# A change to a kernel

A Trainium2 kernel in raw Bass. Each change is traced through the code before it is run; then its result is given, and at the end why.

## The inputs

From the reference program:

~~~python
kernel_name = 'mk_gnn_resnorm_d2_gnn_r8_538fb1'
~~~

The reference program's inputs, by name, type and shape:

~~~text
x: float32 [6250, 64]
src: int32 [206250]
dst: int32 [206250]
edge_attr_64: float32 [206250, 64]
L0_gnn_W: float32 [128, 256]
L0_gnn_att: float32 [1, 4, 128]
L0_gnn_bias: float32 [64]
L0_gnn_bn_gamma: float32 [4]
L0_gnn_bn_beta: float32 [4]
L1_gnn_W1: float32 [64, 64]
L1_gnn_b1: float32 [64]
L1_gnn_W2: float32 [64, 64]
L1_gnn_b2: float32 [64]
~~~

## The kernel

This version passes the check below. Parts that the changes do not touch are left out, as marked.

~~~python
import concourse.bass as bass
from concourse import mybir
from contextlib import ExitStack
fp32 = mybir.dt.float32
bf16 = mybir.dt.bfloat16
i32 = mybir.dt.int32
ALU = mybir.AluOpType
ACT = mybir.ActivationFunctionType
AX = mybir.AxisListType
P = 128
D = 64
H = 4
C = H * D
K = 8
UT = 2
BU = 6
PRE = 3
BC = 7
GD = 8
GB = P // GD
GT = 3
REL = 12
WIN = 42
PARTS = 3
EARLY = 2
DOTS = 3
DOT = C + D + 2
LANE = C + D + 1
RW = DOT + DOTS
AHEAD = 4
NR_BUF = 4
GQ = GB // NR_BUF
CODE = 1024
TURN = 512
WIDE = 4
DEG = 4
EXACT = 256
RANGE = 60.0
fp16 = mybir.dt.float16
CAP_SP = 20.0
EXP_CAP = 4.0e8
BN_EPS = 1e-5
LN_EPS = 1e-5
class Sizes:
    def __init__(self, nodes, edges):
        self.N, self.E = nodes, edges
        self.NB = -(-nodes // (P * BC)) * BC
        self.HB = self.NB + 1
        self.NG = 2 * -(-edges // (2 * P * K))
        self.rem = edges - (self.NG - 1) * P * K
        assert self.rem > 0 and self.rem < P * K and self.rem % K
        units = (self.NG * P * K + self.HB * (P * UT - 1)) // (P * UT)
        self.NUD = (-(-units // BU) | 1) * BU
        self.TTD = self.NUD * UT
        self.UC = max(2, -(-self.NUD // P))
        first = self.NG // 2 // NR_BUF * NR_BUF
        self.groups = (first, self.NG - first)
        units = [(g * P * K + self.HB * (P * UT - 1)) // (P * UT) for g in self.groups]
# ... lines 59 to 63 left out
        self.GC = self.NB * GD
        self.NR = self.NB * GB
        assert self.GC + GD <= TURN and GQ * TURN <= 2048 and self.GC % WIDE == 0
# ... lines 67 to 77 left out
def rounds(eng, n, emit, start=0):
# ... lines 79 to 100 left out
def before(i, j, depth, width):
    return (j - depth, i + 1) if j >= depth else (j - depth + width, i)
# ... lines 103 to 110 left out
def gnn_kernel(nc, x, src, dst, ea, W, att, bias, gamma, beta, W1, b1, W2, b2, out):
# ... lines 112 to 119 left out
    def sb(ctx, name, shape, dt, side=None):
        return ctx.enter_context(nc.sbuf_tensor(own(name), shape, dt, side=side))
    def ps(ctx, name, shape, dt):
        return ctx.enter_context(nc.psum_tensor(own(name), shape, dt))
    def sem(ctx, name):
        if ctx not in stages:
            stages[ctx] = []
            ctx.callback(give_back, ctx)
        stages[ctx].append(nc.alloc_semaphore(own(name)))
        return stages[ctx][-1]
# ... lines 130 to 132 left out
    with top:
        m = {"x_in": x}
        m["rows"] = [nc.dram_tensor(f"rows{h}", (P * n, RW), fp32).ap() for h, n in enumerate(z.TTR)]
# ... lines 136 to 143 left out
        m["io128"] = sb(top, "io128", [P, P], fp32)
        m["io128b"] = sb(top, "io128b", [P, P], bf16)
# ... lines 146 to 151 left out
        m["W2d"] = sb(top, "W2d", [P, C], fp32)
# ... lines 153 to 163 left out
        with ExitStack() as lists:
            m["ioc"] = sb(lists, "ioc", [P, GQ, z.GC], fp16)
# ... lines 166 to 176 left out
        with ExitStack() as edge:
# ... lines 178 to 189 left out
            m["parts0"] = sb(top, "parts0", [P, NB, PARTS, D], bf16, side="right")
# ... lines 191 to 195 left out
            m["early"] = [sb(top, f"adj_early{j}", [P, NB, P], bf16, side="right") for j in range(EARLY)]
# ... lines 197 to 208 left out
def key_stage(nc, z, m, sb, ps, sem, x, src, dst):
    NB, HB, NG, T = z.NB, z.HB, z.NG, z.NG * K
    with ExitStack() as ctx:
# ... lines 212 to 298 left out
        assert tail_flat
        @block.sync
        def _(eng):
            eng.wait_ge(cleared, 4)
            rows = dst[0:rows_flat * T].rearrange("(p t) -> p t", t=T)
            tail = dst[rows_flat * T:z.E].rearrange("(o t) -> o t", o=1)
            eng.dma_start(flat[0:rows_flat, 0:T], rows).then_inc(flat_in, 16)
            eng.dma_start(flat[rows_flat:rows_flat + 1, 0:tail_flat], tail).then_inc(flat_in, 16)
            with nc.allow_non_contiguous_dma(reason="one number of each row"):
                eng.dma_start(flat[0:rows_flat - 1, T:T + 1], rows[1:rows_flat, 0:1]).then_inc(flat_in, 16)
# ... lines 309 to 347 left out
        def _(eng):
# ... lines 349 to 354 left out
            eng.iota(m["io128"][:, :], [[1, P]], base=0, channel_multiplier=0,
                     allow_small_or_imprecise_dtypes=True).then_inc(made, 1)
            eng.iota(m["io128b"][:, :], [[1, P]], base=0, channel_multiplier=0,
# ... lines 358 to 362 left out
            eng.iota(m["ioc"][:, :, :], [[TURN, GQ], [1, z.GC]], base=0, channel_multiplier=0,
# ... lines 364 to 370 left out
            eng.memset(blank[:, :, LANE:LANE + 1], 1.0).then_inc(blanked, 1)
# ... lines 372 to 375 left out
            for h in range(2):
                tail_rows = m["rows"][h].rearrange("(u p k) c -> p u (k c)", p=P, k=UT)
# ... lines 378 to 385 left out
        def _(eng):
            eng.wait_ge(made, 9)
            c = Count()
            eng.tensor_scalar(m["ident"][:, :], m["io128"][:, :], m["pidx"][:, 0:1], None,
                              ALU.is_equal).then_inc(v, c.up() and 1)
            eng.tensor_scalar(m["identb"][:, :], m["io128"][:, :], m["pidx"][:, 0:1], None,
                              ALU.is_equal).then_inc(v, c.up() and 1)
            eng.tensor_scalar(m["tri"][:, :], m["io128"][:, :], m["pidx"][:, 0:1], None,
# ... lines 394 to 404 left out
            eng.tensor_scalar(lean[:, :], m["io128"][:, 0:HB], -1.0, 0.5, ALU.mult, ALU.add).then_inc(leaning, 1)
# ... lines 406 to 415 left out
            eng.tensor_scalar(from8[:, :], m["io128"][:, 0:REL], base8[:, 0:1], 1.0, ALU.add,
# ... lines 417 to 528 left out
            for h in range(2):
                eng.tensor_scalar(gone[:, h, :], uni[0:1, h, :], 0.0, None, ALU.is_equal).then_inc(v, c.up() and 1)
                eng.tensor_scalar(spare[:, h, :], m["io128"][0:1, 0:HB], float(z.NUH[h] + 1), None,
# ... lines 532 to 634 left out
            with eng.Fori(1, NG // 2 - 1) as i:
                counts(i)
            counts(NG // 2 - 1, last=True)
            eng.wait_ge(oh_used[1], NG // 2)
            eng.sem_inc(counted, 1)
def spread_stage(nc, z, m, sb, ps, sem, ea, att):
    NB, HB, NG = z.NB, z.HB, z.NG
    PW = PARTS * WIN
    LO = C + D
    with ExitStack() as ctx:
        rows = [sb(ctx, f"rowS{s}", [P, K, RW], fp32) for s in range(NR_BUF)]
        idx = [sb(ctx, f"idx{s}", [P, K], i32) for s in range(NR_BUF)]
        oh = [sb(ctx, f"ohr{j}", [P, K + 1, HB], bf16) for j in range(2)]
        ranks = sb(ctx, "ranks", [P, K, HB], fp32)
        eaS = [sb(ctx, f"eaS{j}", [P, K, D], fp32) for j in range(2)]
        eaT = [sb(ctx, f"eaT{j}", [P, K // 2, P], fp32) for j in range(2)]
        low = [sb(ctx, f"low{j}", [P, K * P], bf16) for j in range(2)]
        ohT = [sb(ctx, f"ohT{j}", [P, P, K], bf16) for j in range(2)]
        win = [sb(ctx, f"win{j}", [P, C], bf16) for j in range(2)]
        lg = [sb(ctx, f"lgS{h}", [P, 2, 2 * C], fp32) for h in range(2)]
        att_row = sb(ctx, "att_row", [P, H, D], fp32)
        weighed = [sb(ctx, f"weighed{h}", [P, K // 2, DOTS, D], fp32) for h in range(2)]
        multiplied = sem(ctx, "multiplied")
        att_row_in = sem(ctx, "att_row_in")
        dotted = [sem(ctx, f"dotted{h}") for h in range(2)]
        pair = [sb(ctx, f"pairS{q}", [P, GT, 2, WIDE], fp16) for q in range(GQ)]
        one_s = [sb(ctx, f"one_s{r}", [P, GT, P], bf16) for r in range(2)]
        one_c = [sb(ctx, f"one_c{r}", [P, GT, z.GC], bf16) for r in range(2)]
        cnts = [sb(ctx, f"cnts{u}", [P, NB, GB, GD], bf16) for u in range(2)]
        turned = ps(ctx, "turnedS", [P, K // 2, P], fp32)
        pre = [ps(ctx, f"preS{h}", [P, 2, 2 * C], fp32) for h in range(2)]
        psr = ps(ctx, "psr", [P, 512], fp32)
        psa = [ps(ctx, f"psa{r}", [P, 512], fp32) for r in range(2)]
        cleared, v, begun = sem(ctx, "ohpad"), sem(ctx, "v_spread"), sem(ctx, "scatter_begun")
        ea_in = [sem(ctx, f"ea_in{j}") for j in range(2)]
        ea_kept = sem(ctx, "ea_kept")
        sent = [sem(ctx, f"sent{s}") for s in range(NR_BUF)]
        low_in = [sem(ctx, f"low_in{j}") for j in range(2)]
        win_in = [sem(ctx, f"win_in{j}") for j in range(2)]
        pair_in, cols_made, built, copied = ([sem(ctx, f"{n}{q}") for q in range(GQ)] for n in (
            "pair_in", "cols_made", "built", "copied"))
        oh_ready, ohT_made, ranked, summed, idx_ready, turned_ready, evacuated = (sem(ctx, n) for n in (
            "oh_ready", "ohT_made", "ranked", "summed", "idx_ready", "turned_ready", "evacuated"))
        pre_ready, exp_done, out_ready = ([sem(ctx, f"{n}S{h}") for h in range(2)] for n in (
            "pre_ready", "exp_done", "out_ready"))
        degm = sb(ctx, "degm", [P, DEG, P], fp32)
        deg_ready, deg_read, deg_kept = (sem(ctx, n) for n in ("deg_ready", "deg_read", "deg_kept"))
        stored = [sem(ctx, f"adj_stored{u}") for u in range(2)]
        filled = sem(ctx, "filled_second")
        cut = z.groups[0] // NR_BUF
        each = -(-HB // cut)
        fill_rows = [r.rearrange("(u p k) c -> p u (k c)", p=P, k=UT) for r in m["rows"]]
        block = ctx.enter_context(nc.Block())
        full, tail = z.rem // K, z.rem % K
        ea_g = ea[0:(NG - 1) * P * K, :].rearrange("(g p k) d -> g p k d", p=P, k=K)
        last = ea[(NG - 1) * P * K:z.E, :]
        low_g = m["dlow"].rearrange("p t -> (p t)").rearrange("(g o e) -> g o e", o=1, e=P * K)
        def step(b, s):
            return NR_BUF * b + s
        def later(b, s, d):
            return b + (s + d) // NR_BUF, (s + d) % NR_BUF
        def ea_landed(b, s):
            t = step(b, s)
            short = isinstance(t, int) and t == NG - 1 and full
            return (turns(b, s) + 1) * 16 + (16 if short else 0)
# ... lines 700 to 715 left out
        def _(eng):
# ... lines 717 to 771 left out
            eng.dma_start(att_row[:, :, :], att[:, :, D:2 * D].to_broadcast([P, H, D])).then_inc(att_row_in, 16)
# ... lines 773 to 778 left out
            assert each * cut == HB
# ... lines 780 to 783 left out
        def _(eng):
            def scatter(b, s, h=1):
# ... lines 786 to 788 left out
                for part in range(2):
                    eng.wait_ge(dotted[part], t + 1)
                    eng.sem_inc(begun, 1)
                    for k in range(part * K // 2, (part + 1) * K // 2):
                        eng.indirect_dma_start(
                            out=m["rows"][h], out_offset=bass.IndirectOffsetOnAxis(ap=idx[s][:, k:k + 1], axis=0),
                            in_=rows[s][:, k, :], in_offset=None).then_inc(sent[s], 16)
                    if part == 0 and exists(*later(b, s, 1)):
# ... lines 797 to 807 left out
        def _(eng):
# ... lines 809 to 824 left out
            def rank(b, s, h, between):
# ... lines 826 to 833 left out
                eng.tensor_copy(rows[s][:, :, LO:DOT], m["ends"][:, span(t * K, K), :])
                eng.wait_ge(ranked, t + 1)
                own(eng.tensor_tensor(
                    ranks[:, :, :], psr[:, 0:K * HB].rearrange("p (k h) -> p k h", h=HB),
                    m["base"][:, h, None, :].to_broadcast([P, K, HB]), ALU.add), 0)
                eng.tensor_tensor(m["base"][:, h, :], m["base"][:, h, :],
                                  psr[:, K * HB:(K + 1) * HB], ALU.add).then_inc(summed, 1)
                own(eng.tensor_tensor(ranks[:, :, :], ranks[:, :, :], oh[j][:, 0:K, :], ALU.mult), 1)
                assert count.n == steps
                with nc.allow_low_precision(reason="one whole number under 2**24 in each sum"):
                    eng.tensor_reduce(idx[s][:, :], ranks[:, :, :], AX.X, ALU.add).then_inc(idx_ready, 1)
            def columns(b, s, q):
                t = step(b, s)
                r = q % 2
                eng.wait_ge(pair_in[q], (t + 1) * 16)
                o, c = before(t, q, 2, GQ)
                wait(eng, built[o], c)
                shape = [P, GT, z.GC // WIDE, WIDE]
                eng.tensor_tensor(one_c[r][:, :, :].rearrange("p k (a w) -> p k a w", w=WIDE),
                                  m["ioc"][:, q, None, :].rearrange("p k (a w) -> p k a w", w=WIDE).to_broadcast(shape),
                                  pair[q][:, :, 1, None, :].to_broadcast(shape), ALU.is_equal)
            def lanes(b, s, q):
                r = q % 2
                shape = [P, GT, P // WIDE, WIDE]
                eng.tensor_tensor(one_s[r][:, :, :].rearrange("p k (a w) -> p k a w", w=WIDE),
                                  m["io128b"][:, None, :].rearrange("p k (a w) -> p k a w", w=WIDE).to_broadcast(shape),
                                  pair[q][:, :, 0, None, :].to_broadcast(shape), ALU.is_equal).then_inc(cols_made[q], 1)
            def adj(b, s, q):
                columns(b, s, q)
                lanes(b, s, q)
            def multiply(b, s, part):
                t = step(b, s)
                eng.wait_ge(out_ready[part], t + 1)
                wait(eng, dotted[part], t)
                n = K // 2
                eng.tensor_tensor(weighed[part][:, :, :, :].rearrange("p k n d -> p k (n d)"),
                                  rows[s][:, part * n:(part + 1) * n, 0:DOTS * D],
                                  att_row[:, None, 0:DOTS, :].rearrange("p k n d -> p k (n d)")
                                  .to_broadcast([P, n, DOTS * D]), ALU.mult).then_inc(multiplied, 1)
            def add_up(b, s, part):
                n = K // 2
                eng.wait_ge(multiplied, 2 * step(b, s) + part + 1)
                eng.tensor_reduce(rows[s][:, part * n:(part + 1) * n, DOT:DOT + DOTS], weighed[part][:, :, :, :], AX.X,
                                  ALU.add).then_inc(dotted[part], 1)
            def degrees(b):
                eng.wait_ge(deg_ready, b)
                eng.wait_ge(deg_kept, b)
                eng.tensor_tensor(degm[:, :, :], turned[:, :, :],
                                  m["ident"][:, None, :].to_broadcast([P, DEG, P]), ALU.mult).then_inc(deg_read, 1)
                eng.wait_ge(deg_read, b)
                eng.tensor_reduce(m["deg"][:, span(b - 1, 1)], degm[:, :, :].rearrange("p c l -> p (c l)"), AX.X,
                                  ALU.add).then_inc(deg_kept, 1)
            def body(b, s, h=1):
                nxt = later(b, s, 1)
                def between(k):
                    if dense(b):
                        (columns, lanes)[k](b, s, 1)
                rank(b, s, h, between)
                if closes(b, s):
                    degrees(b)
                if dense(b):
                    adj(b, s, 2)
                if exists(*nxt):
                    hots(*nxt)
                    windows(*nxt)
                if dense(b):
                    adj(b, s, 3)
                multiply(b, s, 0)
                if dense(nxt[0]):
                    columns(*nxt, 0)
                add_up(b, s, 0)
                multiply(b, s, 1)
                if dense(nxt[0]):
                    lanes(*nxt, 0)
                add_up(b, s, 1)
            def blocks(b, h):
                for s in range(NR_BUF):
                    body(b, s, h)
            for j in range(2):
                eng.memset(oh[j][:, K, :], 0.0).then_inc(cleared, 1)
            eng.memset(degm[:, :, :], 0.0).then_inc(deg_kept, 1)
            hots(0, 0)
            windows(0, 0)
            adj(0, 0, 0)
            eng.wait_ge(att_row_in, 16)
            by_half(eng, blocks)
            after(eng, body)
        @block.scalar
        def _(eng):
            def keep(b, s, q, u):
                t = step(b, s)
                r = q % 2
                if s == 0 and q == 0:
                    if isinstance(b, int):
                        wait(eng, stored[u], b // 2 * 16)
                    else:
                        eng.wait_ge(stored[u], (b - u) * 8)
                    wait(eng, deg_ready, b - 1)
                eng.wait_ge(built[q], t + 1)
                eng.activation(cnts[u][:, :, GQ * s + q, :], psa[r][:, 0:z.GC].rearrange("p (t d) -> p t d", d=GD),
                               ACT.Copy).then_inc(copied[q], 1)
            def softplus(b, s, h):
                t = step(b, s)
                eng.wait_ge(pre_ready[h], t + 1)
                wait(eng, out_ready[h], t)
                eng.activation(lg[h][:, :, :], pre[h][:, :, :], ACT.Exp,
                               accum_out=m["exps"][:, span(2 * t + h, 1)]).then_inc(exp_done[h], 1)
                eng.wait_ge(exp_done[h], t + 1)
                eng.activation(rows[s][:, 4 * h:4 * h + 4, 0:C].rearrange("p (a q) c -> p q a c", q=2),
                               lg[h][:, :, :].rearrange("p q (a c) -> p q a c", c=C), ACT.Ln,
                               bias=1.0).then_inc(out_ready[h], 1)
            def evacuate(b, s):
                t = step(b, s)
                eng.wait_ge(turned_ready, t + 1)
                wait(eng, pre_ready[1], t - 1)
                eng.activation(eaT[s % 2][:, :, :], turned[:, :, :], ACT.Copy).then_inc(evacuated, 1)
                wait(eng, sent[s], b * 16 * K)
                eng.wait_ge(ea_in[s % 2], ea_landed(b, s))
                eng.activation(rows[s][:, :, C:C + D], eaS[s % 2][:, :, :], ACT.Copy).then_inc(ea_kept, 1)
# ... lines 953 to 970 left out
            def one(b, u):
                for s in range(NR_BUF):
                    body(b, s, u)
            def two(i):
                for u in range(2):
                    one(2 * i + u, u)
# ... lines 977 to 979 left out
            if NB % 2:
                one(NB - 1, 0)
# ... lines 982 to 985 left out
        def _(eng):
# ... lines 987 to 1007 left out
            def product(b, s, h):
# ... lines 1009 to 1012 left out
                for a in range(2):
                    for q in range(2):
                        eng.matmul(pre[h][:, q, a * C:(a + 1) * C], eaT[j][q * D:(q + 1) * D, 2 * h + a, :],
                                   m["W2d"][q * D:(q + 1) * D, :], start=(a == 0), stop=False, skip_group_check=True)
                eng.wait_ge(ohT_made, t + 1)
                eng.wait_ge(win_in[j], (turns(b, s) + 1) * 16)
                for a in range(2):
                    for q in range(2):
                        mm = eng.matmul(pre[h][:, q, a * C:(a + 1) * C], ohT[j][0:PW, :, 4 * h + 2 * a + q],
# ... lines 1022 to 1033 left out
            def adj(b, s, q):
                t = step(b, s)
                r = q % 2
                o, c = before(t, q, 2, GQ)
                eng.wait_ge(cols_made[q], t + 1)
                wait(eng, copied[o], c)
                for k in range(GT):
                    mm = eng.matmul(psa[r][:, 0:z.GC], one_s[r][:, k, :], one_c[r][:, k, :], start=(k == 0),
# ... lines 1042 to 1061 left out
            def one(b, u):
                for s in range(NR_BUF):
                    body(b, s, u)
            def two(i):
                for u in range(2):
                    one(2 * i + u, u)
# ... lines 1068 to 1071 left out
            if NB % 2:
                one(NB - 1, 0)
            after(eng, body)
def sort_stage(nc, z, m, sb, ps, sem):
    HB, NG, T = z.HB, z.NG, z.NG * K
    n_sort = NG // 2
    with ExitStack() as ctx:
        rows = [sb(ctx, f"rowD{j}", [P, K, 2], fp32) for j in range(2)]
# ... lines 1080 to 1107 left out
        def _(eng):
# ... lines 1109 to 1111 left out
            def scatter(i):
                for j in range(2):
                    eng.wait_ge(idx_ready[j], i + 1)
                    eng.sem_inc(begun, 1)
                    for k in range(K):
                        eng.indirect_dma_start(
                            out=m["rows_d"], out_offset=bass.IndirectOffsetOnAxis(ap=idx[j][:, k:k + 1], axis=0),
                            in_=rows[j][:, k, :], in_offset=None).then_inc(sent[j], 16)
# ... lines 1120 to 1123 left out
        def _(eng):
            steps = 6
            def hots(i, j):
# ... lines 1127 to 1132 left out
                eng.tensor_tensor(
                    ohlo[j][:, :, :], m["io128b"][:, None, :].to_broadcast([P, K, P]),
                    lob[:, span(g, K)][:, :, None].to_broadcast([P, K, P]),
                    ALU.is_equal).then_inc(oh_ready[j], 1)
            def rank(i, j):
# ... lines 1138 to 1143 left out
                eng.tensor_copy(rows[j][:, :, 0].bitcast(i32), m["src"][:, span(g, K)])
                eng.tensor_copy(rows[j][:, :, 1], m["lo"][:, span(g, K)])
# ... lines 1146 to 1156 left out
                assert step.n == steps
# ... lines 1158 to 1193 left out
def chunk_transform(nc, z, ctx, sb, ps, sem, m, name, source, w_sb, w_dma, cols, finish, each=None, set_up=None):
# ... lines 1195 to 1262 left out
def fill_last(eng, z, m, rows, fill, h, b, filled):
    u = eng.value_load(m["lastu"][0:1, h, span(b, 1)], min_val=0, max_val=z.NUH[h] + z.HB - 1)
    eng.dma_start(rows[h][:, bass.ds(u, 1), :],
                  fill[:, :, :].rearrange("p (o k) c -> p o (k c)", o=1)).then_inc(filled, 16)
def table_stage(nc, z, m, sb, ps, sem, W):
    NB, HB = z.NB, z.HB
    NP = -(-NB // 2)
    PER, NBITS, NT, NW, NR = 4, 3, 2, 3, 3
    n_chunk = -(-NP // PER)
    with ExitStack() as ctx:
        Wsb = sb(ctx, "Wsb", [P, C], fp32)
        xT = [sb(ctx, f"tab_xT{q}", [P, P], fp32) for q in range(NT)]
        part = [sb(ctx, f"part{q}", [P, 2, C], fp32) for q in range(NR)]
# ... lines 1276 to 1287 left out
        rows = [r.rearrange("(u p k) c -> p u (k c)", p=P, k=UT) for r in m["rows"]]
# ... lines 1289 to 1293 left out
        def left(p):
            return part[p % NR][:, 0:width(p), :]
        @block.sync
        def _(eng):
            for j in range(2):
                eng.dma_start(Wsb[j * D:(j + 1) * D, :], W[0:D, :]).then_inc(w_in, 16)
            for j in range(2):
                eng.dma_start(m["W2d"][j * D:(j + 1) * D, :], W[D:2 * D, :]).then_inc(half_in, 16)
# ... lines 1302 to 1314 left out
        def _(eng):
# ... lines 1316 to 1318 left out
            eng.memset(fill[:, :, LANE:LANE + 1], 1.0).then_inc(zeroed, 1)
            eng.wait_ge(zeroed, 3)
            for b in range(HB):
                fill_last(eng, z, m, rows, fill, 0, b, filled)
# ... lines 1323 to 1367 left out
            def subtract_hi(p):
                eng.wait_ge(hi, p + 1)
                wait(eng, lo, p - NR + 1)
                eng.tensor_tensor(left(p), psW[p % NW][:, 0:width(p), 0:C], own(p, 0), ALU.subtract).then_inc(rest1, 1)
            def subtract_mid(p):
                eng.wait_ge(mid, p + 1)
                eng.tensor_tensor(left(p), left(p), own(p, 1), ALU.subtract).then_inc(rest2, 1)
                eng.wait_ge(rest2, p + 1)
                eng.tensor_copy(own(p, 2), left(p)).then_inc(lo, 1)
            for s in range(NP + 1):
                if s < NP:
                    subtract_hi(s)
                if s >= 1:
                    subtract_mid(s - 1)
def half_stage(nc, z, m, sb, ps, sem, att):
    HB, NU = z.HB, z.NU
    n_it = NU // BU
    with ExitStack() as ctx:
        P3 = sb(ctx, "P3h", [P, HB, PARTS, C], bf16)
        buf = [sb(ctx, f"bufh{j}", [P, UT, 2, C], fp32) for j in range(BU)]
        side = [sb(ctx, f"side{j}", [P, UT, RW - C], fp32) for j in range(BU)]
        one = [sb(ctx, f"one{q}", [P, UT, P], bf16) for q in range(PRE)]
        eaC = [sb(ctx, f"eaC{q}", [P, UT, D], fp32) for q in range(2)]
        eaT = [sb(ctx, f"eaTh{q}", [P, P], fp32) for q in range(2)]
        oneT = [sb(ctx, f"oneT{q}", [P, UT * P], bf16) for q in range(2)]
        lg = [sb(ctx, f"lg{q}", [P, UT, C], fp32) for q in range(PRE)]
        attb = sb(ctx, "attb", [P, 2, H, D], fp32)
        junk = [sb(ctx, f"junk{q}", [P, UT * H, 2, D], bf16) for q in range(2)]
        sums = sb(ctx, "sums", [P, BU * UT * H], fp32)
        turned = [ps(ctx, f"turned{q}", [P, 512], fp32) for q in range(2)]
        psx = [t[:, 0:P] for t in turned]
        pso = [t[:, UT * P:UT * P + UT * P // 2].bitcast(bf16) for t in turned]
        pre = [ps(ctx, f"pre{q}", [P, UT, 2 * C], fp32) for q in range(PRE)]
        def sems(name, n=BU):
            return [sem(ctx, f"{name}{j}") for j in range(n)]
        side_in, out_in, ea_kept, one_ready, second_ready, x_turned, o_turned, x_evac, o_evac, pre_ready, exp_done, sp_ready, \
            sp_read = (sems(s) for s in (
                "side_in", "out_in", "ea_kept", "one_ready", "second_ready", "x_turned", "o_turned", "x_evac", "o_evac",
                "pre_ready", "exp_done", "sp_ready", "sp_read"))
        att_in = sem(ctx, "att_in")
        parts_in = sem(ctx, "parts_in")
        keeping = sem(ctx, "keeping")
        kept = sem(ctx, "sums_kept")
        begun_sums = sem(ctx, "sums_begun")
        block = ctx.enter_context(nc.Block())
        rows = [r.rearrange("(u p k) c -> u p k c", p=P, k=UT) for r in m["rows"]]
        def tiles(i, j, h):
            h = int(i >= z.its[0]) if isinstance(i, int) else h
            return rows[h][span((i - h * z.its[0]) * BU + j, 1)].rearrange("o p k c -> (o p) k c")
        def last(i):
            return isinstance(i, int) and i == n_it - 1
        @block.sync
        def _(eng):
            eng.dma_start(P3[:, :, :, :].rearrange("p b n c -> p b (n c)"),
                          m["ptab"].rearrange("(b p n) c -> p b (n c)", p=P, n=PARTS)).then_inc(parts_in, 16)
            for n in range(2):
                eng.dma_start(attb[:, 1 - n, :, :], att[:, :, n * D:(n + 1) * D].to_broadcast([P, H, D]))\
                   .then_inc(att_in, 16)
            def load_side(i, j, h):
                wait(eng, ea_kept[j], i)
                wait(eng, one_ready[j], i)
                eng.dma_start(side[j][:, :, :], tiles(i, j, h)[:, :, C:RW]).then_inc(side_in[j], 16)
            def load_out(i, j, h):
                wait(eng, sp_read[j], i)
                eng.dma_start(buf[j][:, :, 0, DOTS * D:C], tiles(i, j, h)[:, :, DOTS * D:C]).then_inc(out_in[j], 16)
            def body(i, h):
                for j in range(BU):
                    load_out(i, j, h)
                    if not (last(i) and j + AHEAD >= BU):
                        load_side(*seg(i, j + AHEAD, BU), h)
            for j in range(AHEAD):
                load_side(0, j, 0)
            paired_parts(eng, z.its, body)
        @block.gpsimd
        def _(eng):
            def body(i, h):
                for j in range(BU):
                    o, c = before(i, j, PRE, BU)
                    eng.wait_ge(side_in[j], (i + 1) * 16)
                    wait(eng, o_turned[o], c)
                    eng.sem_inc(keeping, 1)
                    eng.tensor_scalar(one[j % PRE][:, 1, :], m["io128b"][:, :], side[j][:, 1, LANE - C:LANE - C + 1], 0.0,
                                      ALU.add, ALU.is_equal).then_inc(second_ready[j], 1)
                    eng.tensor_copy(m["sums"][:, 0:1 + DOTS, span((i * BU + j) * UT, UT)],
                                    side[j][:, :, LANE - C:RW - C].rearrange("p k n -> p n k"))\
                       .then_inc(begun_sums, 1)
                    o, c = before(i, j, 2, BU)
                    wait(eng, x_turned[o], c)
                    eng.sem_inc(keeping, 1)
                    eng.tensor_copy(eaC[j % 2][:, :, :], side[j][:, :, 0:D]).then_inc(ea_kept[j], 1)
            paired_parts(eng, z.its, body)
        @block.vector
        def _(eng):
            def places(i, j):
                q = j % PRE
                o, c = before(i, j, PRE, BU)
                eng.wait_ge(side_in[j], (i + 1) * 16)
                wait(eng, o_turned[o], c)
                eng.tensor_scalar(one[q][:, 0, :], m["io128b"][:, :], side[j][:, 0, LANE - C:LANE - C + 1], 0.0,
                                  ALU.add, ALU.is_equal).then_inc(one_ready[j], 1)
            def finish(i, j):
                q = j % 2
                o, c = before(i, j, 2, BU)
                eng.wait_ge(out_in[j], (i + 1) * 16)
                eng.wait_ge(sp_ready[j], i + 1)
                wait(eng, sp_read[o], c)
                if j == 0:
                    wait(eng, kept, i)
                for k in range(UT):
                    for h in range(H):
                        n = (j * UT + k) * H + h
                        if h < DOTS:
                            ins = eng.tensor_tensor_reduce(junk[q][:, k * H + h, 0, :],
                                                           buf[j][:, k, 1, h * D:(h + 1) * D],
                                                           attb[:, 1, h, :], 1.0, 0.0, ALU.mult, ALU.add,
                                                           sums[:, n:n + 1])
                        else:
                            ins = eng.tensor_tensor_reduce(junk[q][:, k * H + h, :, :],
                                                           buf[j][:, k, :, h * D:(h + 1) * D],
                                                           attb[:, :, h, :], 1.0, 0.0, ALU.mult, ALU.add,
                                                           sums[:, n:n + 1])
                ins.then_inc(sp_read[j], 1)
            def body(i, h):
                for j in range(BU):
                    if not (last(i) and j + PRE >= BU):
                        places(*seg(i, j + PRE, BU))
                    finish(i, j)
                eng.wait_ge(sp_read[BU - 1], i + 1)
                w = BU * UT
                made = sums[:, :].rearrange("p (t h) -> p h t", h=H)
                eng.tensor_copy(m["alpha"][:, DOTS:H, span(i * w, w)], made[:, DOTS:H, :])
                eng.wait_ge(begun_sums, (i + 1) * BU)
                eng.tensor_tensor(m["alpha"][:, 0:DOTS, span(i * w, w)], m["alpha"][:, 0:DOTS, span(i * w, w)],
                                  made[:, 0:DOTS, :], ALU.add).then_inc(kept, 1)
            eng.wait_ge(att_in, 32)
            for j in range(PRE):
                places(0, j)
            paired_parts(eng, z.its, body)
        @block.scalar
        def _(eng):
            def evacuate(i, j):
                q = j % 2
                o, c = before(i, j, 2, BU)
                wait(eng, pre_ready[o], c)
                eng.wait_ge(x_turned[j], i + 1)
                eng.activation(eaT[q][:, :], psx[q], ACT.Copy).then_inc(x_evac[j], 1)
                eng.activation(oneT[q][:, :], pso[q], ACT.Copy).then_inc(o_evac[j], 1)
            def softplus(i, j):
                q = j % PRE
                o, c = before(i, j, PRE, BU)
                eng.wait_ge(pre_ready[j], i + 1)
                wait(eng, sp_ready[o], c)
                eng.activation(lg[q][:, :, :], pre[q][:, :, 0:C], ACT.Exp,
                               accum_out=m["exps"][:, span(2 * z.NG + i * BU + j, 1)]).then_inc(exp_done[j], 1)
                eng.wait_ge(exp_done[j], i + 1)
                wait(eng, sp_read[j], i)
                eng.activation(buf[j][:, :, 1, 0:C], lg[q][:, :, :], ACT.Ln, bias=1.0).then_inc(sp_ready[j], 1)
            def body(i, h):
                for j in range(BU):
                    if not (last(i) and j + 2 >= BU):
                        evacuate(*seg(i, j + 2, BU))
                    if not (last(i) and j + 1 >= BU):
                        softplus(*seg(i, j + 1, BU))
            eng.preload_act_table_set("natural_log_exp_and_others")
            evacuate(0, 0)
            evacuate(0, 1)
            softplus(0, 0)
            paired_parts(eng, z.its, body)
        @block.tensor
        def _(eng):
            def turn(i, j):
                q = j % 2
                o, c = before(i, j, 2, BU)
                eng.wait_ge(one_ready[j], i + 1)
                eng.wait_ge(second_ready[j], i + 1)
                wait(eng, o_evac[o], c)
                for k in range(UT):
                    mm = eng.transpose(pso[q][:, k * P:(k + 1) * P], one[j % PRE][:, k, :], m["identb"][:, :])
                mm.then_inc(o_turned[j], 1)
                eng.wait_ge(ea_kept[j], i + 1)
                eng.transpose(psx[q], eaC[q][:, :, :].rearrange("p k d -> p (k d)"), m["ident"][:, :]).then_inc(x_turned[j], 1)
            def product(i, j, b):
                q = j % 2
                o, c = before(i, j, PRE, BU)
                eng.wait_ge(x_evac[j], i + 1)
                wait(eng, exp_done[o], c)
                for k in range(UT):
                    eng.matmul(pre[j % PRE][:, k, 0:C], eaT[q][k * D:(k + 1) * D, :], m["W2d"][k * D:(k + 1) * D, :],
                               start=True, stop=False, skip_group_check=True)
                eng.wait_ge(o_evac[j], i + 1)
                for k in range(UT):
                    for n in range(PARTS):
                        mm = eng.matmul(pre[j % PRE][:, k, 0:C], oneT[q][:, k * P:(k + 1) * P],
                                        P3[:, bass.ds(b, 1), n, :].rearrange("p o c -> p (o c)"), start=False,
                                        stop=(n == PARTS - 1), skip_group_check=True)
                mm.then_inc(pre_ready[j], 1)
            def body(i, h):
                for j in range(BU):
                    b = eng.value_load(m["blkS"][0:1, 0, span(i * BU + j, 1)], min_val=0, max_val=HB - 1)
                    if not (last(i) and j + 1 >= BU):
                        turn(*seg(i, j + 1, BU))
                    product(i, j, b)
            eng.wait_ge(parts_in, 16)
            turn(0, 0)
            paired_parts(eng, z.its, body)
def edge_stage(nc, z, m, sb, ps, sem, att, W):
    HB, NU = z.HB, z.NU
    n_it = NU // BU
    with ExitStack() as ctx:
        P3 = sb(ctx, "P3g", [P, HB, PARTS, C], bf16)
        Wsb = sb(ctx, "Wg", [P, C], fp32)
        buf = [sb(ctx, f"buf{j}", [P, UT, 2 * D + 2], fp32) for j in range(BU)]
        one = [sb(ctx, f"one{q}", [P, UT, P], bf16) for q in range(PRE)]
        dist = [sb(ctx, f"dist_e{q}", [P, UT - 1, P], bf16) for q in range(PRE)]
        xeT = [sb(ctx, f"xeT{q}", [P, UT * P], fp32) for q in range(2)]
        oneT = [sb(ctx, f"oneT{q}", [P, UT * P], bf16) for q in range(2)]
        lg = [sb(ctx, f"lg{q}", [P, UT * 2 * C], fp32) for q in range(PRE)]
        sp = [sb(ctx, f"sp{q}", [P, UT, 2, H, D], fp32) for q in range(2)]
        attb = sb(ctx, "attb", [P, 2, H, D], fp32)
        junk = [sb(ctx, f"junk{q}", [P, UT * H, 2, D], bf16) for q in range(2)]
        sums = sb(ctx, "sums", [P, BU * UT * H], fp32)
        turned = [ps(ctx, f"turned{q}", [P, 512], fp32) for q in range(2)]
        psx = [t[:, 0:UT * P] for t in turned]
        pso = [t[:, UT * P:UT * P + UT * P // 2].bitcast(bf16) for t in turned]
        pre = [ps(ctx, f"pre{q}", [P, UT, 2, C], fp32) for q in range(PRE)]
# ... lines 1593 to 1605 left out
        rows = [r.rearrange("(u p k) c -> u p k c", p=P, k=UT) for r in m["rows"]]
        def tiles(i, j, h):
            h = int(i >= z.its[0]) if isinstance(i, int) else h
            return rows[h][span((i - h * z.its[0]) * BU + j, 1)].rearrange("o p k c -> (o p) k c")
# ... lines 1610 to 1612 left out
        def _(eng):
# ... lines 1614 to 1616 left out
            for n in range(2):
                eng.dma_start(attb[:, n, :, :], att[:, :, n * D:(n + 1) * D].to_broadcast([P, H, D]))\
# ... lines 1619 to 1652 left out
        def _(eng):
            def places(i, j):
                q = j % PRE
                o, c = before(i, j, PRE, BU)
                eng.wait_ge(row_in[j], (i + 1) * 16)
                wait(eng, o_turned[o], c)
                eng.tensor_scalar(one[q][:, 0, :], m["io128b"][:, :], buf[j][:, 0, 2 * D + 1:2 * D + 2], 0.0,
                                  ALU.add, ALU.is_equal).then_inc(one_ready[j], 1)
                eng.tensor_copy(m["nloA"][:, span((i * BU + j) * UT, UT)], buf[j][:, :, 2 * D + 1]).then_inc(lo_kept[j], 1)
            def finish(i, j):
                q = j % 2
                o, c = before(i, j, 2, BU)
# ... lines 1665 to 1667 left out
                eng.scalar_tensor_tensor(sp[q][:, :, :, :, :].rearrange("p k s h d -> p (k s h d)"),
                                         lg[j % PRE][:, :], CAP_SP,
                                         pre[j % PRE][:, :, :, :].rearrange("p k s c -> p (k s c)"),
# ... lines 1671 to 1674 left out
                for k in range(UT):
                    for h in range(H):
                        n = (j * UT + k) * H + h
                        ins = eng.tensor_tensor_reduce(junk[q][:, k * H + h, :, :], sp[q][:, k, :, h, :],
                                                       attb[:, :, h, :], 1.0, 0.0, ALU.mult, ALU.add,
                                                       sums[:, n:n + 1])
                ins.then_inc(sp_read[j], 1)
            def body(i, h):
                for j in range(BU):
                    if not (last(i) and j + PRE >= BU):
                        places(*seg(i, j + PRE, BU))
# ... lines 1686 to 1691 left out
            for j in range(PRE):
# ... lines 1693 to 1695 left out
        def _(eng):
            def places(i, j):
                q = j % PRE
                o, c = before(i, j, PRE, BU)
                eng.wait_ge(row_in[j], (i + 1) * 16)
                wait(eng, o_turned[o], c)
                distances(eng, dist[q], m["io128b"][:, :], lambda k: buf[j][:, 1, 2 * D + 1:2 * D + 2])\
                    .then_inc(dist_ready, 1)
                eng.wait_ge(dist_ready, i * BU + j + 1)
                near(eng, one[q][:, 1:UT, :], dist[q]).then_inc(one_ready[j], 1)
            def evacuate(i, j):
                q = j % 2
                o, c = before(i, j, 2, BU)
# ... lines 1709 to 1711 left out
                eng.activation(oneT[q][:, :], pso[q], ACT.Copy).then_inc(o_evac[j], 1)
            def softplus(i, j):
                q = j % PRE
                o, c = before(i, j, PRE, BU)
                eng.wait_ge(pre_ready[j], i + 1)
                wait(eng, sp_ready[o], c)
                eng.activation(lg[q][:, :], pre[q][:, :, :, :].rearrange("p k s c -> p (k s c)"), ACT.Exp)\
                   .then_inc(exp_done[j], 1)
                eng.wait_ge(exp_done[j], i + 1)
                eng.activation(lg[q][:, :], lg[q][:, :], ACT.Ln, bias=1.0).then_inc(ln_done[j], 1)
            def body(i, h):
                for j in range(BU):
                    if not (last(i) and j + PRE >= BU):
                        places(*seg(i, j + PRE, BU))
# ... lines 1726 to 1730 left out
            for j in range(PRE):
# ... lines 1732 to 1737 left out
        def _(eng):
            def turn(i, j):
                q = j % 2
                o, c = before(i, j, 2, BU)
# ... lines 1742 to 1744 left out
                for k in range(UT):
                    mm = eng.transpose(pso[q][:, k * P:(k + 1) * P], one[j % PRE][:, k, :], m["identb"][:, :])
# ... lines 1747 to 1750 left out
            def product(i, j, b):
                q = j % 2
                o, c = before(i, j, PRE, BU)
                eng.wait_ge(o_evac[j], i + 1)
                wait(eng, sp_ready[o], c)
                for k in range(UT):
                    xt = xeT[q][:, k * P:(k + 1) * P]
                    eng.matmul(pre[j % PRE][:, k, 1, :], xt, Wsb[:, :], start=True, stop=True)
                    eng.matmul(pre[j % PRE][:, k, 0, :], xt[D:2 * D, :], Wsb[D:2 * D, :], start=True, stop=False,
                               skip_group_check=True)
                    for n in range(3):
                        mm = eng.matmul(pre[j % PRE][:, k, 0, :], oneT[q][:, k * P:(k + 1) * P],
# ... lines 1763 to 1783 left out
def softmax_stage(nc, z, m, sb, ps, sem, gamma, beta):
    TT = z.TT
    A = m["alpha"]
    with ExitStack() as ctx:
# ... lines 1788 to 1814 left out
        def _(eng):
            def exp(n, h):
                eng.wait_ge(capped, n * H + h + 1)
                eng.activation(t1[:, h, :], t1[:, h, :], ACT.Exp).then_inc(exp_done, 1)
# ... lines 1819 to 1889 left out
def node_max_stage(nc, z, m, sb, ps, sem):
    A = m["alpha"]
    with ExitStack() as ctx:
# ... lines 1893 to 1921 left out
        def _(eng):
            def block_of(i, k):
                return eng.value_load(m["blkS"][0:1, 0, span(i, 1)], min_val=0, max_val=z.HB - 1)
            def maxima(i):
                b = block_of(i, 0)
                for k in range(UT):
                    t = i * UT + k
                    for h in range(H):
                        ins = eng.tensor_scalar(pick[:, h, :], m["io128"][:, :], loA[:, span(t, 1)],
# ... lines 1931 to 1938 left out
            def take_off(i):
                for k in range(UT):
                    t = i * UT + k
                    eng.tensor_scalar(hot[:, :], m["io128"][:, :], loA[:, span(t, 1)], None,
# ... lines 1943 to 1973 left out
def weight_stage(nc, z, m, sb, ps, sem, bias):
    A = m["alpha"]
    with ExitStack() as ctx:
# ... lines 1977 to 1994 left out
        def _(eng):
            eng.wait_ge(negated, 1)
            for h in range(H):
                eng.activation(A[:, h, :], A[:, h, :], ACT.Exp, bias=less[:, h:h + 1]).then_inc(exp_done, 1)
def message_stage(nc, z, m, sb, ps, sem):
    n_it = z.NU // BU
    with ExitStack() as ctx:
        oj = [sb(ctx, f"oj{j}", [P, UT, H, D], fp32) for j in range(BU)]
        ND = BU
        msg = [sb(ctx, f"msg{q}", [P, UT, C + H], fp32) for q in range(ND)]
        one = [sb(ctx, f"onem{q}", [P, UT, P], fp32) for q in range(ND)]
# ... lines 2006 to 2017 left out
        rows = [r.rearrange("(u p k) c -> u p k c", p=P, k=UT) for r in m["rows"]]
        def tiles(i, j, h):
            h = int(i >= z.its[0]) if isinstance(i, int) else h
            return rows[h][span((i - h * z.its[0]) * BU + j, 1)].rearrange("o p k c -> (o p) k c")
# ... lines 2022 to 2047 left out
        def _(eng):
            def away(i, j):
                o, c = before(i, j, ND, BU)
                wait(eng, summed[o], c)
                for k in range(UT if j in BOTH else 1):
                    ins = eng.activation(dist[j % ND][:, k, :], m["io128"][:, :], ACT.Abs,
                                         bias=m["nloA"][:, span((i * BU + j) * UT + k, 1)])
                ins.then_inc(dist_ready, 1)
            def body(i, h):
                for j in range(BU):
# ... lines 2058 to 2061 left out
                    eng.activation(one[j % ND][:, 0:n, :], dist[j % ND][:, 0:n, :], ACT.Relu, bias=1.0,
# ... lines 2063 to 2069 left out
        def _(eng):
            def product(i, j):
                q = j % ND
                o, c = before(i, j, ND, BU)
                t = (i * BU + j) * UT
                wait(eng, summed[o], c)
                if j not in BOTH:
                    eng.tensor_scalar(one[q][:, 1, :], m["io128b"][:, :], m["nloA"][:, span(t + 1, 1)], 0.0, ALU.add,
# ... lines 2078 to 2084 left out
            def add(i, j, b):
                eng.wait_ge(summed[j], i + 1)
                o, c = before(i, j, 1, BU)
# ... lines 2088 to 2100 left out
        def _(eng):
            def sums(i, h):
                for j in range(BU):
# ... lines 2104 to 2110 left out
                    for k in range(UT):
                        mm = eng.matmul(psm[j][:, 0:C + H], one[q][:, k, :], msg[q][:, k, :], start=(k == 0),
# ... lines 2113 to 2561 left out
def gather_stage(nc, z, m, sb, ps, sem, n):
    n_it = z.NUD // BU
    with ExitStack() as ctx:
# ... lines 2565 to 2568 left out
        one = [sb(ctx, f"oneg{n}{q}", [P, UT, P], fp32) for q in range(2)]
# ... lines 2570 to 2576 left out
        assert n_it % 2 == 1
# ... lines 2578 to 2614 left out
        def _(eng):
            eng.wait_ge(cleared, 1)
            eng.wait_ge(rd_in, 16)
            def places(i, a, j):
                s, q = a * BU + j, j % 2
                o, c = before(i, s, 2, NS)
                wait(eng, summed[o], c)
                for k in range(UT):
                    t = ((2 * i + a) * BU + j) * UT + k
                    eng.tensor_scalar(one[q][:, k, :], m["io128"][:, :],
                                      rd[:, span(t, 1), 1],
                                      None, ALU.is_equal).then_inc(one_ready[s], 1)
            def add(i, a, j):
# ... lines 2628 to 2631 left out
                o, c = before(i, s, 1, NS)
# ... lines 2633 to 2641 left out
        def _(eng):
            def emit(i, a):
                for j in range(BU):
                    s, q = a * BU + j, j % 2
                    o, c = before(i, s, BU, NS)
# ... lines 2647 to 2649 left out
                    for k in range(UT):
                        mm = eng.matmul(psg[j][:, 0:D], one[q][:, k, :], g[s][:, k, :], start=(k == 0),
# ... lines 2652 to 2711 left out
~~~

## The check

Each version is built for the chip and then run in the instruction-level simulator with its race detector on. The run must end, and the outputs must be finite and agree with the reference within bounds. A version can fail by a data race, a semaphore race, a deadlock, NaN or inf, wrong values, a read of memory that it has not written, or a refusal by the build. The simulator fills memory that was never written with NaN and refuses most reads of bytes that still belong to an earlier tile. The race detector takes semaphore waits and drains, with what follows from them, as order. Queue order serves between TensorE's matmuls and transposes, except in the row-tile case below; on another engine it does not order a compute instruction's write after an earlier compute instruction's read, whatever the distance. It also counts as data races, when nothing orders them, two engines on one PSUM bank and 32-partition quadrant, reads included; two matmuls from different row tiles of one tiling mode into one bank and quadrant; and two Pool instructions in which different Q7 cores both read or both write the same 16 partitions, the cores being counted from each operand's start partition. A wait on an engine's compute instruction covers its earlier compute instructions. Most reads of SBUF or PSUM bytes last written under another tensor's name are refused, padding included.

## Change 1, to the kernel above

~~~diff
--- before.py
+++ after.py
@@ -23,7 +23,7 @@
 WIN = 42
 PARTS = 3
 EARLY = 2
-DOTS = 3
+DOTS = 2
 DOT = C + D + 2
 LANE = C + D + 1
 RW = DOT + DOTS
@@ -664,7 +664,11 @@
         turned = ps(ctx, "turnedS", [P, K // 2, P], fp32)
         pre = [ps(ctx, f"preS{h}", [P, 2, 2 * C], fp32) for h in range(2)]
         psr = ps(ctx, "psr", [P, 512], fp32)
-        psa = [ps(ctx, f"psa{r}", [P, 512], fp32) for r in range(2)]
+        psa_att = ps(ctx, "psa", [P, 2, 512], fp32)
+        psa = [psa_att[:, r, :] for r in range(2)]
+        attp = psa_att[:, 0:DOTS, 512 - D:512]
+        assert DOTS <= 2 and z.GC + D <= 512
+        att_kept = sem(ctx, "att_row_kept")
         cleared, v, begun = sem(ctx, "ohpad"), sem(ctx, "v_spread"), sem(ctx, "scatter_begun")
         ea_in = [sem(ctx, f"ea_in{j}") for j in range(2)]
         ea_kept = sem(ctx, "ea_kept")
@@ -866,10 +870,9 @@
                 eng.wait_ge(out_ready[part], t + 1)
                 wait(eng, dotted[part], t)
                 n = K // 2
-                eng.tensor_tensor(weighed[part][:, :, :, :].rearrange("p k n d -> p k (n d)"),
-                                  rows[s][:, part * n:(part + 1) * n, 0:DOTS * D],
-                                  att_row[:, None, 0:DOTS, :].rearrange("p k n d -> p k (n d)")
-                                  .to_broadcast([P, n, DOTS * D]), ALU.mult).then_inc(multiplied, 1)
+                eng.tensor_tensor(weighed[part][:, :, :, :],
+                                  rows[s][:, part * n:(part + 1) * n, 0:DOTS * D].rearrange("p k (n d) -> p k n d", d=D),
+                                  attp[:, None, :, :].to_broadcast([P, n, DOTS, D]), ALU.mult).then_inc(multiplied, 1)
             def add_up(b, s, part):
                 n = K // 2
                 eng.wait_ge(multiplied, 2 * step(b, s) + part + 1)
@@ -916,6 +919,8 @@
             windows(0, 0)
             adj(0, 0, 0)
             eng.wait_ge(att_row_in, 16)
+            eng.tensor_copy(attp, att_row[:, 0:DOTS, :]).then_inc(att_kept, 1)
+            eng.wait_ge(att_kept, 1)
             by_half(eng, blocks)
             after(eng, body)
         @block.scalar
~~~

### Trace

1. Hunks in order.
   - `DOTS` goes from 3 to 2. This alters `RW = DOT + DOTS`, `weighed`, the row DRAM tensors, `side`, and the h split in `half_stage`.
   - `psa`, two one-bank PSUM tensors, becomes views of `psa_att` [P, 2, 512] fp32. `attp` is columns 448..511 of both halves. Semaphore `att_kept` is new.
   - `multiply` reads `attp` where it read `att_row`.
   - The vector prologue gains a `tensor_copy` into `attp` with `then_inc(att_kept, 1)`, then a wait for 1.

2. `DOTS = 2`. DOT = 256 + 64 + 2 = 322, so RW = 324. `add_up` writes columns 322:324, and scatter sends all RW columns. `side` has RW - C = 68 columns. LANE - C = 65, so the slice 65:68 holds 3 columns, matching `m["sums"][:, 0:1 + DOTS, ...]`. The allocation of `m["sums"]` is left out. In `finish`, heads 0 and 1 use only the half `buf[j][:, k, 1, ...]`. Heads 2 and 3 use both halves, and `load_out` brings 128:256 into half 0, exactly those heads. `made[:, 0:DOTS]` and `made[:, DOTS:H]` split 2 and 2. The printed lines agree with one another.

3. Does PSUM space hold? `turned` is 4 * 128 * 4 = 2048 bytes, one bank. Each `pre` is 2 * 512 * 4 = 4096 bytes, giving four banks for two. `psr` is one and `psa_att` is 4096 bytes, two banks. The total is 8 of 8, as before. Half r of `psa_att` is a full 2 KiB, so `psa[r]` is one whole bank, and the adjacency matmul stays inside it.

4. Do the columns overlap? The matmul writes `psa[r][:, 0:z.GC]`. `psr` is read to K * HB + HB = 9 * HB columns of 512, so HB is at most 56 and NB at most 55. GC is then at most 440, and 440 + 64 = 504, which fits the new assert. The bytes are disjoint.

5. Is `multiply` legal? The inputs are `rows[s]` in SBUF and `attp` in PSUM, one PSUM tensor input, which VectorE may take. The shapes are [P, 4, 2, 64] for the output, the rearranged rows and the broadcast. `attp` steps 512 on n and 1 on d, three free dims with the zero-step k. The write to PSUM is fp32, a 4-byte dtype. Operands are legal.

6. Can a matmul with `start=(k == 0)` destroy `attp`? The Trainium skill's PSUM page says that the first matmul of a group clears the written bits of the whole bank but leaves unwritten data readable by VectorE. The values in 448..511 therefore survive. They are written by the new copy before any `multiply`, and `wait_ge(att_kept, 1)` orders the same-engine read after the write. `att_row_in` reaches 16 before the copy reads `att_row`. No NaN comes from here.

7. Disjoint bytes are not enough: the same page guards by bank and quadrant, and the check counts two engines there. So what orders the prologue copy against TensorE? Vector queue: `hots(0, 0)`, `windows(0, 0)`, `adj(0, 0, 0)`, `eng.wait_ge(att_row_in, 16)`, `eng.tensor_copy(attp, ...)`. In `adj(0, 0, 0)` the call `lanes` ends with `.then_inc(cols_made[0], 1)`, making it 1. TensorE in `adj(0, 0, 0)` does `eng.wait_ge(cols_made[0], 1)`, then its wait on `copied[o]`. With t = 0, q = 0, depth 2 and width 4, `before` gives (2, 0), a count of 0, so nothing holds it. It then issues GT = 3 matmuls into `psa[0][:, 0:GC]`, all 128 partitions of the first bank.

8. Meanwhile the vector queue waits only for `att_row_in`, raised by the DMA of `att`. That DMA does not depend on `built[0]` in the printed lines; some lines around it are left out. The copy writes columns 448..511 of both banks, all four quadrants. TensorE does not wait on `att_kept`: its only printed increment is on the copy and its only printed wait is on vector. So the matmul and the copy are unordered in both directions. ScalarE's `keep(0, 0, 0, 0)`, which waits for `built[0]` at 1 and reads `psa[0]`, is likewise unordered with the copy.

9. The steady loop. In `body(b, s)` with dense b, vector runs `adj(b, s, 2)`, `adj(b, s, 3)`, then `multiply(b, s, 0)`. `columns` for q = 3 waits `built[1]` only, and for q = 2 waits `built[0]`. So neither `built[2]` nor `built[3]` is waited for before `multiply`. Its waits are `out_ready[part]` at t + 1 and `dotted[part]` at t. `out_ready` follows `pre_ready`, from TensorE's `product`. Whether TensorE's adjacency groups 2 and 3 come before that product is in left-out lines.

10. Even if they did, ScalarE's `keep` reads bank r of `psa`. Nothing printed in `multiply` waits for `copied[2]` or `copied[3]`; only ScalarE's own order in left-out lines could help. After `lanes(*nxt, 0)` raises `cols_made[0]`, TensorE may also write bank 0 for the next step, and the next `multiply` for part 0 again has no wait on it. For the middle trip t = 5, `multiply(1, 1, 1)` reads both banks after `columns(*nxt, 0)` and its predecessors have let groups run. Part 1 waits only `out_ready[1]` at 6.

11. Could the new code deadlock first? `att_kept` has one increment and one wait for 1 on the queue that makes it; `att_row_in` comes from a DMA. No cycle is added.

12. Weighing. Spaces, shapes, operand rules and values hold up. The new accesses put VectorE on the two banks that TensorE writes and ScalarE reads. The prologue copy against the first adjacency matmul of bank 0 is unordered on the printed lines and is met first; the reads in `multiply` add further pairs. The forecast is a PSUM bank conflict reported as a data race.

Verdict before the run: it fails with a data race (chance of passing: 3 in 100).

### Result

The version failed with a data race.

~~~text
PsumBankConflict: PSUM bank conflict (core 0): PE WRITE(psa) and the earlier DVE WRITE(psa) both use PSUM bank 6, partitions 0-31, and nothing orders them: the earlier instruction is DVE instruction #241 and engine PE is only synchronized with DVE instructions through #240.
Prior Instruction I-5376 : DVE TensorCopy wait:S[att_row_in]>=16 out=[dt.float32@psa_set+448:[[1024, 128], [512, 2], [1, 64]]] in=[dt.float32@att_row_set:[[256, 128], [1, 128]]]  update:S[att_row_kept]++1
Current Instruction I-7800 :  PE Matmult wait:S[cols_made0]>=1 out=[dt.float32@psa_set:[[1024, 128], [1, 392]]] in=[dt.bfloat16@one_c0_set:[[1176, 128], [1, 392]], dt.bfloat16@one_s0_set:[[384, 128], [1, 128]]] start_tensor_calc=True stop_tensor_calc=False tile_size=(128, 128) tile_position=(0, 0) 
~~~

## Trying a fix

Steps 7 and 8 found it: DVE #241 is the copy into `attp`, the PE Matmult waiting on `cols_made0` is the first in bank 6. A repair must order that copy before `cols_made[0]`, and the reads of steps 9 and 10 after both banks' last `keep`.

~~~diff
--- before.py
+++ after.py
@@ -870,4 +870,7 @@
                 eng.wait_ge(out_ready[part], t + 1)
                 wait(eng, dotted[part], t)
+                if dense(b):
+                    for q in range(GQ - 2, GQ):
+                        eng.wait_ge(copied[q], t + 1)
                 n = K // 2
                 eng.tensor_tensor(weighed[part][:, :, :, :],
@@ -918,8 +921,8 @@
             hots(0, 0)
             windows(0, 0)
-            adj(0, 0, 0)
             eng.wait_ge(att_row_in, 16)
             eng.tensor_copy(attp, att_row[:, 0:DOTS, :]).then_inc(att_kept, 1)
             eng.wait_ge(att_kept, 1)
+            adj(0, 0, 0)
             by_half(eng, blocks)
             after(eng, body)
~~~

`cols_made[0]` now follows the copy, and each `multiply` follows the last `keep` of both banks. The next write waits for `lanes(*nxt, 0)`, already behind both multiplies. The new risk is a deadlock, should left-out lines place `keep` for group 3 behind work that needs this step's `multiply`; that is unlikely, since groups belong to their step. A fault of `DOTS = 2` in later stages may also have been hidden. Chance of passing: 70 in 100.

The patched version passed the check.

The run confirms that with the prologue copy moved and the two waits added, every part of the change passes; it was not run on a chip. The patch cures the fault and keeps `attp` in PSUM. The move is not the only repair, as "must" suggests: a wait for `att_kept` on TensorE before its first adjacency matmul would also order the copy. `multiply` can no longer run beside groups 2 and 3 of its step; whether it did before rests on left-out lines. The move was not run without the waits on `copied`, so the need for them is not shown, and for part 1 they repeat counts already met. That a deadlock was unlikely was a guess at left-out lines, which the run bore out.

## Why change 1 failed

The rule that decides the case: two engines may not be unordered on one bank and quadrant, even where their columns are disjoint. The check states it, and the Trainium skill's PSUM page agrees.

Before the change, on the printed lines, TensorE wrote these banks and ScalarE read them, ordered by `built` and `copied`. VectorE read `att_row` in SBUF, so it needed no order there.

A chip can be harmed. The same page measured TensorE and VectorE writes at disjoint columns of one bank (on one host): `PSUM_COLLISION` was raised and the VectorE write was mostly dropped. Whether these two overlap in time on a chip was not tried.

The trace in hindsight. Steps 7 and 8 decided it.

Step 10 is false twice. "the next `multiply` for part 0 again has no wait on it": before that multiply, `adj(b, s, 2)` calls `columns`, which waits for `built[0]` of the same step (`before(t, 2, 2, 4)` gives (0, t + 1)). "Part 1 waits only `out_ready[1]` at 6": `multiply` also waits for `dotted[1]` at 5, and where the next step is dense `columns(*nxt, 0)` has already waited for `built[2]` at 6.

Step 9 says that `columns` for q = 3 "waits `built[1]` only"; it also waits for `pair_in[3]`, which does not change the case.

Steps 9 and 10 rest partly on left-out TensorE and ScalarE bodies. Their suspected conflict of the `multiply` reads with `keep` or later groups was never shown by a message: the first run stopped at the copy, and the patched version orders those reads by its waits on `copied`.

To carry over. When an operand moves into spare columns of a PSUM bank that another engine reads or writes, check order per bank and quadrant, reads included, and do not leave out the prologue. A write placed after the increment that releases TensorE is not covered by that increment.
